# Attention phase on the vector engine: the token-major transpose and reciprocal of the head outputs cut into steps placed between the row-maximum units

A Trainium2 kernel in raw Bass, reviewed for correctness before it was run.

## The reference

~~~python
import numpy as np
import jax
import jax.numpy as jnp
def _softmax(x, axis=-1):
    return jax.nn.softmax(x, axis=axis)
def _gelu(x):
    return jax.nn.gelu(x, approximate=True)
def _silu(x):
    return jax.nn.silu(x)
def _sigmoid(x):
    return jax.nn.sigmoid(x)
def _layernorm(x, axis=-1, eps=1e-05):
    m = jnp.mean(x, axis=axis, keepdims=True)
    v = jnp.var(x, axis=axis, keepdims=True)
    return (x - m) / jnp.sqrt(v + eps)
def _scatter_add(tgt, idx, src, axis=0):
    return tgt.at[idx].add(src)
def _segment_sum(src, seg, n):
    return jax.ops.segment_sum(src, seg, n)
kernel_name = 'mk_xattn_ffn_d1_seqx_r4_e438a9'
def setup_inputs(seed: int=0):
    np.random.seed(seed)
    _w = jnp.asarray
    def _rec_inputs():
        import jax
        import jax.numpy as jnp
        _rk = jax.random.key(seed)
        x = -1.394e-06 + 0.9999 * jax.random.normal(jax.random.fold_in(_rk, 1), (8, 512, 256), jnp.float32)
        _lenS = 512 - jax.random.randint(jax.random.fold_in(_rk, 7), (8,), 0, max(1, 512 // 4) + 1, jnp.int32)
        _lenS2 = 512 - jax.random.randint(jax.random.fold_in(_rk, 8), (8,), 0, max(1, 512 // 4) + 1, jnp.int32)
        _ctx_1024P = jax.random.normal(jax.random.fold_in(_rk, 11), (8, 16, 256), jnp.float32)
        _ctx_1024c = jax.random.dirichlet(jax.random.fold_in(_rk, 511), 0.3 * jnp.ones((16,), jnp.float32), (8, 512))
        _ctx_1024t = jnp.einsum('bsk,bkd->bsd', _ctx_1024c, _ctx_1024P)
        _ctx_1024t = _ctx_1024t * jax.lax.rsqrt(jnp.mean(jnp.square(_ctx_1024t)) + 1e-12) * 0.953939
        ctx_1024 = -0.000292821 + 1.00034 * (_ctx_1024t + 0.3 * jax.random.normal(jax.random.fold_in(_rk, 611), (8, 512, 256), jnp.float32))
        return (x, ctx_1024)
    x, ctx_1024 = _rec_inputs()
    def _L0_xattn_setup():
        import jax, jax.numpy as jnp
        import numpy as np
        NUM_HEADS = 16
        D_MODEL = 256
        LN_EPS = 1e-05
        key = jax.random.key(seed)
        ks = jax.random.split(key, 10)
        B, S, D = (2, 512, D_MODEL)
        s = 1.0 / np.sqrt(D)
        return {'encoded': jax.random.normal(ks[0], (B, S, D), jnp.float32), 'decoded': jax.random.normal(ks[1], (B, S, D), jnp.float32), 'Wq': jax.random.normal(ks[2], (D, D), jnp.float32) * s, 'bq': jax.random.normal(ks[3], (D,), jnp.float32) * s, 'Wk': jax.random.normal(ks[4], (D, D), jnp.float32) * s, 'bk': jax.random.normal(ks[5], (D,), jnp.float32) * s, 'Wv': jax.random.normal(ks[6], (D, D), jnp.float32) * s, 'bv': jax.random.normal(ks[7], (D,), jnp.float32) * s, 'gamma': jnp.ones((D,), jnp.float32), 'beta': jnp.zeros((D,), jnp.float32)}
    _L0_xattn_all = _L0_xattn_setup()
    _L0_xattn_in = {k: v for k, v in _L0_xattn_all.items() if k in ('Wq', 'bq', 'Wk', 'bk', 'Wv', 'bv', 'gamma', 'beta')}
    del _L0_xattn_all
    def _L0_ffn_setup():
        import jax, jax.numpy as jnp
        import numpy as np
        B, S, H, E = (2, 2048, 256, 8)
        SCALE = 0.5
        key = jax.random.key(seed)
        k1, k2 = jax.random.split(key)
        x = jax.random.normal(k1, (B, S, H), dtype=jnp.float32)
        gate_w = jax.random.normal(k2, (E, H), dtype=jnp.float32) * 0.02
        coeff = SCALE * (1.0 + 0.05 * jnp.arange(E, dtype=jnp.float32))
        expert_w = coeff[:, None, None] * jnp.eye(H, dtype=jnp.float32)
        return {'x': x, 'gate_w': gate_w, 'expert_w': expert_w}
    _L0_ffn_all = _L0_ffn_setup()
    _L0_ffn_in = {k: v for k, v in _L0_ffn_all.items() if k in ('gate_w', 'expert_w')}
    del _L0_ffn_all
    return {'x': x, 'ctx_1024': ctx_1024, 'L0_xattn_Wq': _L0_xattn_in['Wq'], 'L0_xattn_bq': _L0_xattn_in['bq'], 'L0_xattn_Wk': _L0_xattn_in['Wk'], 'L0_xattn_bk': _L0_xattn_in['bk'], 'L0_xattn_Wv': _L0_xattn_in['Wv'], 'L0_xattn_bv': _L0_xattn_in['bv'], 'L0_xattn_gamma': _L0_xattn_in['gamma'], 'L0_xattn_beta': _L0_xattn_in['beta'], 'L0_ffn_gate_w': _L0_ffn_in['gate_w'], 'L0_ffn_expert_w': _L0_ffn_in['expert_w']}
def reference(x, ctx_1024, L0_xattn_Wq, L0_xattn_bq, L0_xattn_Wk, L0_xattn_bk, L0_xattn_Wv, L0_xattn_bv, L0_xattn_gamma, L0_xattn_beta, L0_ffn_gate_w, L0_ffn_expert_w):
    import jax
    import jax.numpy as jnp
    def _L0_xattn_ref(encoded, decoded, Wq, bq, Wk, bk, Wv, bv, gamma, beta):
        import jax, jax.numpy as jnp
        import numpy as np
        NUM_HEADS = 16
        D_MODEL = 256
        LN_EPS = 1e-05
        B, Sq, D = decoded.shape
        H = NUM_HEADS
        dh = D // H
        q = decoded @ Wq.T + bq
        k = encoded @ Wk.T + bk
        v = encoded @ Wv.T + bv
        q = q.reshape(B, Sq, H, dh).transpose(0, 2, 1, 3)
        k = k.reshape(B, -1, H, dh).transpose(0, 2, 1, 3)
        v = v.reshape(B, -1, H, dh).transpose(0, 2, 1, 3)
        qk = jnp.einsum('bhqd,bhkd->bhqk', q, k)
        qk = jnp.where(jnp.isnan(qk), -jnp.inf, qk)
        attn = jax.nn.softmax(qk, axis=-1)
        attn = jnp.where(jnp.isnan(attn), 0.0, attn)
        v = jnp.where(jnp.isnan(v), 0.0, v)
        z = jnp.einsum('bhqk,bhkd->bhqd', attn, v)
        z = z.reshape(B, Sq, D)
        x = z + decoded
        mu = jnp.mean(x, axis=-1, keepdims=True)
        var = jnp.var(x, axis=-1, keepdims=True)
        return (x - mu) * jax.lax.rsqrt(var + LN_EPS) * gamma + beta
    def _L0_ffn_ref(x, gate_w, expert_w):
        import jax, jax.numpy as jnp
        import numpy as np
        B, S, H, E = (2, 2048, 256, 8)
        SCALE = 0.5
        scores = jnp.einsum('bsh,eh->bse', x, gate_w)
        chosen = jnp.argmax(scores, axis=-1)
        onehot = jax.nn.one_hot(chosen, gate_w.shape[0], dtype=x.dtype)
        expert_out = jnp.einsum('bsh,efh->bsef', x, expert_w)
        return x + jnp.einsum('bsef,bse->bsf', expert_out, onehot)
    x = x + _L0_xattn_ref(ctx_1024, _layernorm(x, axis=-1), L0_xattn_Wq, L0_xattn_bq, L0_xattn_Wk, L0_xattn_bk, L0_xattn_Wv, L0_xattn_bv, L0_xattn_gamma, L0_xattn_beta)
    x = x + _L0_ffn_ref(_layernorm(x, axis=-1), L0_ffn_gate_w, L0_ffn_expert_w)
    return x
_drawn_inputs = setup_inputs
def setup_inputs(seed=0):
    import zlib
    import numpy as np
    out = dict(_drawn_inputs(seed))
    spreads = {'L0_xattn_gamma': (1.0, 0.2), 'L0_xattn_beta': (0.0, 0.1)}
    factors = {}
    for name, (base, spread) in spreads.items():
        noise = np.random.default_rng([zlib.crc32(name.encode()), seed]).standard_normal(out[name].shape)
        drawn = base * np.exp(spread * noise) if base else spread * noise
        out[name] = jnp.asarray(drawn.astype(out[name].dtype))
    for name, factor in factors.items():
        out[name] = (out[name] * factor).astype(out[name].dtype)
    return out
~~~

## The kernel before

This version passed the check below.

Parts that the change does not touch are left out, as marked.

~~~python
from contextlib import ExitStack
import concourse.bass as bass
from concourse import mybir
P = 128
F32 = mybir.dt.float32
F32R = mybir.dt.float32r
BF16 = mybir.dt.bfloat16
ALU = mybir.AluOpType
ACT = mybir.ActivationFunctionType
AX_X = mybir.AxisListType.X
H = 16
EPS = 1e-5
Q_BLOCKS = (1, 0, 1, 0, 0, 2)
K_BLOCKS = (0, 1, 1, 0, 2, 0)
Q_STORED = (1, 0, 2)
K_STORED = (2, 0, 1, 0)
Q_PAIRS = (0, 0, 1)
K_PAIRS = (1, 2, 0)
NBLK = len(Q_BLOCKS)
def xattn_ffn_kernel(nc: bass.Bass, x, ctxT, WqT, bq, WkT, bk, WvT, bv, gamma, beta, gateT, expertT, identity_in, out):
    B, S, D = x.shape
    DH = D // H
    TT = S // P
    KC = D // P
    E = gateT.shape[1]
    HG = 4
    NG = H // HG
    GALL = B * NG
    HH = H // KC
    ROWS = NBLK * DH
    SROWS = ROWS + 3
    NT = B * TT
    LOADS = 16
    with ExitStack() as ctx:
        def sb(name, shape, dt=F32):
            return ctx.enter_context(nc.sbuf_tensor(name, shape, dt))
        def sem(name):
            return ctx.enter_context(nc.semaphore(name))
# ... lines 39 to 52 left out
        NE = E * D
# ... lines 54 to 66 left out
        k_op = sb("k_op", [P, H, S], BF16)
        v_aug = sb("v_aug", [P, 2, TT, HG, 2 * DH])
        zT = sb("zT", [P, 2, S])
        zt = sb("zt", [P, 2, DH, 2 * DH])
        z_sb = sb("z_sb", [P, 2, DH, DH])
        row_max = sb("row_max", [P, 2, 32])
        maxT = sb("maxT", [P, 2, 32])
        shift = sb("shift", [P, 2, 32])
        recip = sb("recip", [P, 2, DH])
        shift_parts = sb("shift_parts", [P, 2, 3, 32], BF16)
        shift_rest = sb("shift_rest", [P, 2, 32])
# ... lines 78 to 81 left out
        ps = ctx.enter_context(nc.psum_tensor("ps", [P, 8, 512], F32))
# ... lines 83 to 96 left out
        xn = [take(TT * D).rearrange("p (t d) -> p t d", t=TT),
              zT[:, :, :].rearrange("p j (a d) -> p (j a) d", d=D)]
        wk_lo, wv_lo, wq_lo = [
            nc.alloc_sbuf_tensor_at(name, [P, KC, D], F32R, offset=w_offset + 4 * KC * D * i)[:, :, :]
# ... lines 101 to 125 left out
        op_scr = nc.dram_tensor("op_scr", [B, 2, KC, len(K_STORED) * DH, HH * S], BF16, kind="Internal").ap()
        sh_scr = nc.dram_tensor("sh_scr", [2, 3, P, 32], BF16, kind="Internal").ap()
# ... lines 128 to 166 left out
        STORES = (len(Q_STORED) * LOADS, len(K_STORED) * LOADS)
        op_loaded = [sem(f"op_loaded{g}") for g in range(NG)]
        OP_LOADS = (len(Q_PAIRS) + len(K_PAIRS)) * LOADS
# ... lines 170 to 182 left out
        pv_done = sem("pv_done")
        zT_done = sem("zT_done")
        zt_done = sem("zt_done")
        recip_done = sem("recip_done")
        z_done = sem("z_done")
        y_done = sem("y_done")
        experts_in = sem("experts_in")
# ... lines 190 to 213 left out
        EARLY = 3
        MIX = E - 2
# ... lines 216 to 219 left out
        ST_BANKS = (0, 1, 7)
        ST_BATCH = NG * HG * TT
        def st_bank(n):
            return ps[:, ST_BANKS[n % 3], :]
        def st_before(n):
            return n - 2 if n >= 3 else max(m for m in range(-ST_BATCH, 0) if (m + ST_BATCH) % 3 == n % 3) + 1
        def mx_bank(G, n):
            if known(G) and G == 0:
                first = 2 if n == 0 or n % 2 else 0
            else:
                first = 4 - 2 * (n % 2)
            return ps[:, first:first + 2, :]
        ZT_BANK = 6
# ... lines 233 to 238 left out
        def _(sp):
# ... lines 240 to 259 left out
            def store_parts(n, j, side):
                sp.wait_ge(lo_done[side], n + 1)
                sp.wait_ge(mid_done[side], n + 1)
                for i, part in reversed(list(enumerate((Q_STORED, K_STORED)[side]))):
                    sp.dma_start(op_scr[n, side, :, DH * i:DH * (i + 1), :].rearrange("m r (h s) -> (r h) m s", s=S),
                                 parts[j][:, side, part, :, :]).then_inc(op_stored[side][j], LOADS)
            def phase1(p):
# ... lines 267 to 279 left out
            def load_op(b, g):
                m, h0 = g * HG // HH, g * HG % HH
                for side, dst, pairs in ((0, q_op, Q_PAIRS), (1, k_op, K_PAIRS)):
                    for i, start in enumerate(pairs):
                        sp.dma_start(dst[2 * DH * i:2 * DH * (i + 1), HG * g:HG * (g + 1), :],
                                     op_scr[b, side, m, DH * start:DH * (start + 2), h0 * S:(h0 + HG) * S].rearrange(
                                         "r (h s) -> r h s", s=S)).then_inc(op_loaded[g], LOADS)
            def load_shift(G, g, store):
# ... lines 288 to 309 left out
            def phase2(b):
# ... lines 311 to 313 left out
                for g in range(NG):
                    G = NG * b + g
                    if not (known(G) and G + 3 >= GALL):
                        if not (known(G) and G == 0):
                            sp.wait_ge(st_ready, HG * TT * G)
                        load_op(b + (g + 3) // NG, (g + 3) % NG)
                    if not (known(G) and G + 1 >= GALL):
                        load_shift(G + 1, (g + 1) % NG, True)
            for_batches(sp, phase2)
            sp.wait_ge(st_ready, HG * TT * (GALL - 2))
            for j in range(2):
                sp.dma_start(x_res[j], x_t[j]).then_inc(x_res_in[j], LOADS)
# ... lines 326 to 328 left out
            def phase3(pair, last):
                for j in range(2):
                    T = 2 * pair + j
# ... lines 332 to 343 left out
        def _(pool):
# ... lines 345 to 392 left out
            def add_z(G, tile, i):
                pool.wait_ge(recip_done, G + 1)
                nc.gpsimd.tensor_tensor(z_sb[:, i, :, :], zt[:, i, :, 0:DH],
                                        recip[:, i, :].rearrange("p (c a) -> p c a", a=1).broadcast_to([P, DH, DH]),
                                        ALU.mult).then_inc(z_done, 1)
                pool.wait_ge(z_done, G + 1)
                y = normed[:, tile, :].rearrange("p (c d) -> p c d", d=DH)
                nc.gpsimd.tensor_tensor(y, y, z_sb[:, i, :, :], ALU.add).then_inc(y_done, 1)
            def phase2(b):
                for g in range(NG):
                    G = NG * b + g
                    if not (known(G) and G < 2):
                        pool.wait_ge(pv_done, G - 1)
                    nc.gpsimd.tensor_copy(v_aug[:, g % 2, :, :, 0:DH],
                                          v_all[:, b, :, HG * DH * g:HG * DH * (g + 1)].rearrange("p t (h d) -> p t h d", d=DH)
                                          ).then_inc(v_aug_done, 1)
                    if not (known(G) and G + 1 >= GALL):
                        low_shift(G + 1, (g + 1) % 2)
                    if not (known(G) and G < 2):
# ... lines 412 to 438 left out
            make_x1(1, 1, 0)
            add_z(GALL - 2, GALL - 2, 0)
            start_sum(0, 0)
            make_x1(2, 0, 1)
            def phase3(p):
                for j in range(2):
                    T = 2 * p + j
# ... lines 446 to 449 left out
                    if known(T) and T == 0:
                        add_z(GALL - 1, GALL - 1, 1)
                    finish_sum(T, j, p)
            phase3(0)
# ... lines 454 to 458 left out
        def _(act):
# ... lines 460 to 471 left out
                act.wait_ge(rest_done[side], KC * (n + 1))
                nc.scalar.activation(parts[j][:, side, 1, :, :], rest[:, side, :, :], ACT.Copy).then_inc(mid_done[side], 1)
            def high_shift(G, i):
                act.wait_ge(maxT_ready, G + 1)
                if not (known(G) and G < 2):
                    act.wait_ge(sh_stored, LOADS * (G - 1))
                nc.scalar.activation(shift_parts[:, i, 0, :], maxT[:, i, :], ACT.Copy, scale=-1.0).then_inc(sh_hi, 1)
                nc.scalar.activation(shift[:, i, :], maxT[:, i, :], ACT.Copy, scale=-1.0).then_inc(shift_set, 1)
            def high_ctx(n, j, p):
                act.wait_ge(ctx_loaded[j], LOADS * (p + 1))
                if not (known(n) and n < 2):
                    act.wait_ge(v_ready, n - 1)
                nc.scalar.activation(ctx_hi[j], ctx_in[j], ACT.Copy).then_inc(ctx_high, 1)
            nc.scalar.activation(std[:, 0, 0:1], eps[:, 0:1], ACT.Copy).then_inc(std_done, 1)
            act.wait_ge(wk_in, LOADS)
            nc.scalar.activation(wk_hi, wk, ACT.Copy).then_inc(w_high, 1)
            high_ctx(0, 0, 0)
            take_std(0, 0)
            act.wait_ge(wv_in, LOADS)
            nc.scalar.activation(wv_hi, wv, ACT.Copy).then_inc(w_high, 1)
            act.wait_ge(wq_in, LOADS)
            nc.scalar.activation(wq_hi, wq, ACT.Copy).then_inc(w_high, 1)
            act.wait_ge(bias_k_in, LOADS)
            act.wait_ge(bias_q_in, LOADS)
            def phase1(p):
                for j in range(2):
                    n = 2 * p + j
                    last = known(n) and n == B - 1
                    if not last:
                        high_ctx(n + 1, 1 - j, p + j)
                    high_parts(n, j, p, 1, k_ready, 4, bias_k)
                    act.wait_ge(xT_ready, n + 1)
                    nc.scalar.activation(xnT_hi, ps[:, 0:KC, :], ACT.Copy).then_inc(xnT_high, 1)
                    if not last:
                        take_std(n + 1, 1 - j)
                    if not (known(n) and n == 0):
                        middle_part(n - 1, 1 - j, 0)
                    middle_part(n, j, 1)
                    act.wait_ge(xn_done, n + 1)
                    nc.scalar.activation(normed[:, bass.ds(TT * n, TT), :], xn[j], ACT.Copy).then_inc(xn_kept, 1)
                    high_parts(n, j, p, 0, q_ready, 4 if last else 2, bias_q)
            phase1(0)
            with act.Fori(1, B // 2 - 1) as p:
                phase1(p)
            phase1(B // 2 - 1)
            middle_part(B - 1, 1, 0)
            high_shift(0, 0)
            def e_take_std(r, n=2):
                act.wait_ge(e_var, r + 1)
                if not (known(r) and r == 0):
                    act.wait_ge(e_rstd, r)
                nc.scalar.activation(std[:, 0, 0:n], mv[:, 0, 0:n, 1], ACT.Sqrt, bias=eps[:, 0:1]).then_inc(e_std, 1)
            def take_zT(G, i):
                act.wait_ge(pv_done, G + 1)
                if not (known(G) and G < 2):
                    act.wait_ge(zt_done, G - 1)
                elif G == 0:
                    act.wait_ge(xn_kept, B)
                nc.scalar.activation(zT[:, i, :], ps[:, ZT_BANK, :], ACT.Copy).then_inc(zT_done, 1)
            def phase2(b):
                for g in range(NG):
                    G = NG * b + g
                    for h in range(HG):
                        for kt in range(TT):
                            n = HG * TT * G + TT * h + kt
                            act.wait_ge(st_ready, n + 1)
                            if h == 0 and kt == 0 and known(G) and G == 1:
                                for side in range(2):
                                    for j in range(2):
                                        act.wait_ge(op_stored[side][j], STORES[side] * (B // 2))
                            if h == 0 and kt == 0 and not (known(G) and G < 2):
                                act.wait_ge(pv_done, G - 1)
                            nc.scalar.activation(probs[:, g % 2, h, kt, :], st_bank(TT * (HG * g + h) + kt), ACT.Exp).then_inc(exp_done, 1)
                            if h == 1 and kt == 0 and not (known(G) and G + 1 >= GALL):
                                high_shift(G + 1, (g + 1) % 2)
                    if not (known(G) and G < 1):
                        take_zT(G - 1, (g + 1) % 2)
                    if known(G) and G == GALL - 3:
                        e_take_std(0, EARLY)
            for_batches(act, phase2)
            def take_xfT(T, j):
                act.wait_ge(xfT_ready, T + 1)
                if not (known(T) and T < 2):
                    act.wait_ge(expert_ready, (E // 2) * (T - 1))
                nc.scalar.activation(xfT[j], ps[:, 4, 0:D].rearrange("p (c s) -> p c s", c=KC), ACT.Copy).then_inc(xfT_whole, 1)
                act.wait_ge(xfT_whole, T + 1)
                nc.scalar.activation(xfT_hi[:, j, :, :], xfT[j], ACT.Copy).then_inc(xfT_high, 1)
            def scale_last(T, j):
                act.wait_ge(best_done, 4 * (T + 1))
                if not (known(T) and T < 2):
                    act.wait_ge(sum_done, 3 * (T - 1))
                act.wait_ge(expert_ready, (E // 2) * (T + 1))
                for e in range(2):
                    nc.scalar.activation(scaled[j][:, e, :], ps[:, E // 2 - 1, e * D:(e + 1) * D], ACT.Copy,
                                         scale=chosen[j][:, MIX + e:MIX + e + 1]).then_inc(scaled_done, 1)
            e_take_std(1)
            take_xfT(0, 0)
            take_zT(GALL - 1, 1)
            def phase3(p):
                for j in range(2):
                    T = 2 * p + j
                    if not (known(T) and T + 1 >= NT):
                        e_take_std(T + 2)
                        take_xfT(T + 1, 1 - j)
                    scale_last(T, j)
            phase3(0)
            with act.Fori(1, NT // 2 - 1) as p:
                phase3(p)
            phase3(NT // 2 - 1)
        @block.vector
        def _(dve):
# ... lines 583 to 591 left out
            def norm_batch(n, j):
                dve.wait_ge(std_done, n + 2)
                nc.vector.reciprocal(rstd[:, j, :], std[:, j, :]).then_inc(rstd_done, 1)
                dve.wait_ge(rstd_done, n + 1)
                dve.wait_ge(var_done, n + 1)
# ... lines 597 to 603 left out
            def take_rest(n, j, side, bank, bias):
# ... lines 605 to 607 left out
                for m in range(KC):
                    dve.wait_ge(hi_done[side], KC * n + m + 1)
                    nc.vector.scalar_tensor_tensor(rest[:, side, m, :], ps[:, bank + m, :], bias[:, m:m + 1],
                                                   parts[j][:, side, 0, m, :], ALU.add, ALU.subtract).then_inc(rest_done[side], 1)
            def row_maxima(G, i, unit):
                dve.wait_ge(scores_ready, 2 * HG * G + unit + 1)
                nc.vector.reduce_max(row_max[:, i, 2 * unit:2 * unit + 2], mx_bank(G, unit), AX_X).then_inc(max_done, 1)
            def transpose_max(G, i):
                dve.wait_ge(max_done, 2 * HG * (G + 1))
                if not (known(G) and G < 2):
                    dve.wait_ge(shift_set, G - 1)
                nc.vector.transpose(maxT[:, i, :], row_max[:, i, :]).then_inc(maxT_ready, 1)
            def low_weight(i, w, w_hi, w_lo):
                dve.wait_ge(w_high, i + 1)
                nc.vector.tensor_tensor(w_lo, w, w_hi.bitcast(F32), ALU.subtract).then_inc(w_low, 1)
            low_weight(0, wk, wk_hi, wk_lo)
            dve.wait_ge(ctx_loaded[0], LOADS)
            dve.wait_ge(ctx_high, 1)
            nc.vector.tensor_tensor(ctx_lo[0], ctx_in[0], ctx_hi[0].bitcast(F32), ALU.subtract).then_inc(ctx_low, 1)
            batch_stats(0, 0, 0)
            low_weight(1, wv, wv_hi, wv_lo)
            norm_batch(0, 0)
            low_weight(2, wq, wq_hi, wq_lo)
            dve.wait_ge(bias_k_in, LOADS)
            dve.wait_ge(bias_v_in, LOADS)
            dve.wait_ge(bias_q_in, LOADS)
            def phase1(p):
                for j in range(2):
                    n = 2 * p + j
                    last = known(n) and n == B - 1
                    def first_max(*units):
                        if last:
                            for unit in units:
                                row_maxima(0, 0, unit)
                    if last:
                        dve.wait_ge(consts_set, 4 + E)
                    else:
                        batch_stats(n + 1, 1 - j, p + j)
                    if not (known(n) and n == 0):
                        take_rest(n - 1, 1 - j, 0, 2, bias_q)
                    first_max(0)
                    take_rest(n, j, 1, 4, bias_k)
                    dve.wait_ge(xT_ready, n + 1)
                    dve.wait_ge(xnT_high, n + 1)
                    nc.vector.tensor_tensor(xnT_lo, ps[:, 0:KC, :], xnT_hi.bitcast(F32), ALU.subtract).then_inc(xnT_low, 1)
                    first_max(1)
                    if not last:
                        norm_batch(n + 1, 1 - j)
                    dve.wait_ge(v_ready, n + 1)
                    for i in range(2):
                        ins = nc.vector.tensor_tensor(v_all[:, n, 2 * i:2 * i + 2, :],
                                                      ps[:, 6 + i, :].rearrange("p (t d) -> p t d", t=2),
                                                      bias_v[:, :].rearrange("p (a d) -> p a d", a=1).broadcast_to([P, 2, D]), ALU.add)
                    ins.then_inc(v_done, 1)
                    first_max(2, 3, 4)
                    if last:
                        take_rest(n, j, 0, 4, bias_q)
                    first_max(*range(5, 2 * HG))
            phase1(0)
            with dve.Fori(1, B // 2 - 1) as p:
                phase1(p)
            phase1(B // 2 - 1)
            transpose_max(0, 0)
            def token_major(G, i):
                dve.wait_ge(zT_done, G + 1)
                if not (known(G) and G < 2):
                    dve.wait_ge(z_done, G - 1)
                nc.vector.transpose(zt[:, i, :, :], zT[:, i, :].rearrange("p (a c) -> p c a", c=DH)).then_inc(zt_done, 1)
                dve.wait_ge(zt_done, G + 1)
                nc.vector.reciprocal(recip[:, i, :], zt[:, i, :, DH]).then_inc(recip_done, 1)
            for unit in range(2 * HG):
                row_maxima(1, 1, unit)
            source = {0: lambda T, j: normed[:, T, :], 1: lambda T, j: x1[j]}
            def gather_stats(slots, count):
                dve.wait_ge(e_stats, count)
                carry_wait_dve()
                for i in slots:
                    ins = nc.vector.bn_aggr(mv[:, 0, i, :], bn[:, 0, i, :])
                ins.then_inc(e_var, 1)
            def invert_std(r, n):
                dve.wait_ge(e_std, r + 1)
                nc.vector.reciprocal(rstd[:, 0, 0:n], std[:, 0, 0:n]).then_inc(e_rstd, 1)
            def apply_norm(i, T, j, slot):
                if i == 0:
                    if not (known(T) and T < 2):
                        dve.wait_ge(x1_done, T - 1)
                elif not (known(T) and T < 2):
                    dve.wait_ge(even_set, T - 1)
                    dve.wait_ge(xfT_ready, T - 1)
                nc.vector.tensor_scalar((u, xf)[i][j], source[i](T, j), mv[:, 0, slot, 0:1], rstd[:, 0, slot:slot + 1],
                                        ALU.subtract, ALU.mult).then_inc((u_done, xf_done)[i], 1)
            def two_norms(r, a, b, between):
                todo = [(i, t) for i, t in ((0, a), (1, b)) if t is not None]
                dve.wait_ge(x1_done, b[0] + 1)
                for i, t in todo:
                    nc.vector.bn_stats(bn[:, 0, i, :], source[i](*t)).then_inc(e_stats, 1)
                between[0]()
                gather_stats([i for i, _ in todo], NT + r if a is None else 2 * r + 2)
                between[1]()
                invert_std(r, 2)
                dve.wait_ge(e_rstd, r + 1)
                dve.wait_ge(e_var, r + 1)
                for i, t in reversed(todo):
                    apply_norm(i, *t, i)
            def phase2(b):
                for g in range(NG):
                    G = NG * b + g
                    for unit in range(2 * HG):
                        if not (known(G) and G + 2 >= GALL):
                            row_maxima(G + 2, g % 2, unit)
                        if unit == 0 and not (known(G) and G + 1 >= GALL):
                            transpose_max(G + 1, (g + 1) % 2)
                        if unit == 2 and not (known(G) and G < 2):
                            token_major(G - 2, g % 2)
                    if known(G) and G == GALL - 4:
                        dve.wait_ge(y_done, EARLY)
                        for T in range(EARLY):
                            nc.vector.bn_stats(bn[:, 0, T, :], normed[:, T, :]).then_inc(e_stats, 1)
                        gather_stats(range(EARLY), EARLY)
                    if known(G) and G == GALL - 2:
                        dve.wait_ge(experts_in, LOADS)
                        nc.vector.tensor_copy(experts_hi[:, :, :], experts).then_inc(experts_cut, 1)
                        invert_std(0, EARLY)
                        dve.wait_ge(e_rstd, 1)
                        dve.wait_ge(st_ready, HG * TT * (GALL - 2))
                        apply_norm(0, 0, 0, 0)
                        apply_norm(0, 1, 1, 1)
            for_batches(dve, phase2)
            dve.wait_ge(experts_cut, 1)
            dve.wait_ge(v_aug_done, GALL)
            nc.vector.tensor_tensor(experts_lo[:, :, :], experts, experts_hi[:, :, :].bitcast(F32), ALU.subtract).then_inc(experts_ready, 1)
            def choose(T, j, step):
                score = ps[:, 5, 0:E]
                if step == 0:
                    dve.wait_ge(gate_ready, T + 1)
                    nc.vector.reduce_max(best, score, AX_X).then_inc(best_done, 1)
                elif step == 1:
                    dve.wait_ge(best_done, 4 * T + 1)
                    nc.vector.scalar_tensor_tensor(tied, score, best, rank_weight[:, :], ALU.is_equal, ALU.mult).then_inc(best_done, 1)
                elif step == 2:
                    dve.wait_ge(best_done, 4 * T + 2)
                    nc.vector.reduce_max(first, tied, AX_X).then_inc(best_done, 1)
                else:
                    if not (known(T) and T < 2):
                        dve.wait_ge(scaled_done, 2 * (T - 1))
                    dve.wait_ge(best_done, 4 * T + 3)
                    nc.vector.tensor_scalar(chosen[j], rank_weight[:, :], first, None, ALU.is_equal).then_inc(best_done, 1)
            def mix(T, j, e):
                if e == 0:
                    dve.wait_ge(best_done, 4 * T + 4)
                    dve.wait_ge(even_set, T + 1)
                if e % 2 == 0:
                    dve.wait_ge(expert_ready, (E // 2) * T + e // 2 + 1)
                if e >= 2:
                    dve.wait_ge(mix_done, MIX * T + e - 1)
                out_e = ps[:, e // 2, (e % 2) * D:(e % 2 + 1) * D]
                if e == 1:
                    if not (known(T) and T < 2):
                        dve.wait_ge(sum_done, 3 * (T - 1))
                    nc.vector.tensor_scalar(odd[j], out_e, chosen[j][:, e:e + 1], None, ALU.mult).then_inc(mix_done, 1)
                else:
                    total = (even, odd)[e % 2][j]
                    nc.vector.scalar_tensor_tensor(total, out_e, chosen[j][:, e:e + 1], total, ALU.mult, ALU.add).then_inc(mix_done, 1)
            def low_xfT(T, j):
                dve.wait_ge(xfT_high, T + 1)
                if not (known(T) and T < 2):
                    dve.wait_ge(expert_ready, (E // 2) * (T - 1))
                nc.vector.tensor_tensor(xfT_lo[:, j, :, :], xfT[j],
                                        xfT_hi[:, j, :, :].bitcast(F32), ALU.subtract).then_inc(xfT_low, 1)
            apply_norm(0, 2, 0, 2)
            dve.wait_ge(x1_done, 1)
            nc.vector.bn_stats(bn[:, 0, 1, :], x1[0]).then_inc(e_stats, 1)
            gather_stats([1], EARLY + 1)
            token_major(GALL - 2, 0)
            invert_std(1, 2)
            dve.wait_ge(e_rstd, 2)
            dve.wait_ge(e_var, 2)
            apply_norm(1, 0, 0, 1)
            low_xfT(0, 0)
            dve.wait_ge(y_done, GALL - 4)
            def phase3(p):
                for j in range(2):
                    T = 2 * p + j
                    def early():
                        choose(T, j, 0)
                        choose(T, j, 1)
                    def middle():
                        choose(T, j, 2)
                        choose(T, j, 3)
                    def late():
                        mix(T, j, 0)
                        mix(T, j, 1)
                    if known(T) and T + 1 >= NT:
                        early(), middle(), late()
                        for e in range(2, MIX):
                            mix(T, j, e)
                    else:
                        a = None if known(T) and T + 3 >= NT else (T + 3, 1 - j)
                        two_norms(T + 2, a, (T + 1, 1 - j), [early, middle])
                        late()
                        low_xfT(T + 1, 1 - j)
                        mix(T, j, 2)
                        mix(T, j, 3)
                        mix(T, j, 4)
                        mix(T, j, 5)
                    if known(T) and T == 0:
                        token_major(GALL - 1, 1)
            phase3(0)
            dve.wait_ge(y_done, GALL)
            with dve.Fori(1, NT // 2 - 2) as p:
                phase3(p)
            phase3(NT // 2 - 2)
            phase3(NT // 2 - 1)
        @block.tensor
        def _(pe):
            def thirds(dst, pairs):
                for n, (l, r) in enumerate(pairs):
                    ins = nc.tensor.matmul(dst, l, r, start=(n == 0), stop=(n == len(pairs) - 1))
                return ins
            batch_of = {}
            def G_batch(G):
                return G // NG if known(G) else batch_of["b"]
            def G_pair(G):
                return G // 2 + 1 if known(G) else 2 * batch_of["b"] + batch_of["g"] // 2 + 1
            def score_unit(G, g, h, half):
                for qt in (2 * half, 2 * half + 1):
                    score(G, g, h, qt)
            def score(G, g, h, qt):
                unit = 2 * h + qt // 2
                if qt % 2 == 0:
                    if h == 0 and qt == 0:
                        b = G_batch(G)
                        pe.wait_ge(op_loaded[g], OP_LOADS * (b + 1))
                    if known(G) and G == 0:
                        if unit == 0:
                            pe.wait_ge(rest_done[0], KC * (B - 1))
                        elif unit == 2:
                            pe.wait_ge(xnT_low, B)
                        else:
                            pe.wait_ge(max_done, max(unit - 1, 1))
                    else:
                        pe.wait_ge(max_done, 2 * HG * G + unit - 1)
                hd = HG * g + h
                ins = nc.tensor.matmul(mx_bank(G, unit)[:, qt % 2, :], q_op[0:ROWS, hd, qt * P:(qt + 1) * P], k_op[0:ROWS, hd, :],
                                       start=True, stop=True)
                if qt % 2:
                    ins.then_inc(scores_ready, 1)
            def phase1(p):
                for j in range(2):
                    n = 2 * p + j
                    first = known(n) and n == 0
                    last = known(n) and n == B - 1
                    def first_max(*units):
                        if last:
                            for unit in units:
                                score_unit(0, 0, unit // 2, unit % 2)
                    if first:
                        pe.wait_ge(w_low, 1)
                        pe.wait_ge(w_high, 1)
                    pe.wait_ge(ctx_high, n + 1)
                    pe.wait_ge(ctx_low, n + 1)
                    if not first:
                        pe.wait_ge(rest_done[1], KC * n)
                    for m in range(KC):
                        cols = slice(m * P, (m + 1) * P)
                        ins = thirds(ps[:, 4 + m, :], [(w[:, c, cols], t[:, c, :]) for c in range(KC) for w, t in (
                            (wk_hi, ctx_hi[j]), (wk_lo, ctx_hi[j]), (wk_hi, ctx_lo[j]))])
# ... lines 875 to 885 left out
                    if first:
                        pe.wait_ge(w_low, 2)
                        pe.wait_ge(w_high, 2)
                    else:
                        pe.wait_ge(v_done, n)
                    for t in range(TT):
                        rows = slice(t * P, (t + 1) * P)
                        ins = thirds(ps[:, 6 + t // 2, (t % 2) * D:(t % 2 + 1) * D], [(x[:, c, rows], w[:, c, :]) for c in range(KC) for x, w in (
                            (ctx_hi[j], wv_hi), (ctx_lo[j], wv_hi), (ctx_hi[j], wv_lo))])
# ... lines 895 to 905 left out
                    for m in range(KC):
                        cols = slice(m * P, (m + 1) * P)
                        ins = thirds(ps[:, (4 if last else 2) + m, :], [(w[:, c, cols], t[:, c, :]) for c in range(KC) for w, t in (
                            (wq_hi, xnT_hi), (wq_lo, xnT_hi), (wq_hi, xnT_lo))])
                    ins.then_inc(q_ready, 1)
# ... lines 911 to 928 left out
            def attend(G, i, kt):
                if kt == 0:
                    pe.wait_ge(v_aug_done, G + 1)
                    if not (known(G) and G == 0):
                        pe.wait_ge(zT_done, G)
                pe.wait_ge(exp_done, HG * TT * G + (HG - 1) * TT + kt + 1)
                for h in range(HG):
                    ins = nc.tensor.matmul(ps[2 * DH * h:2 * DH * (h + 1), ZT_BANK, :], v_aug[:, i, kt, h, :],
                                           probs[:, i, h, kt, :], start=(kt == 0), stop=(kt == TT - 1),
                                           tile_position=(0, 2 * DH * h))
                if kt == TT - 1:
                    ins.then_inc(pv_done, 1)
            for h in range(HG):
                for half in range(2):
                    score_unit(1, 1, h, half)
            def phase2(b):
                for g in range(NG):
                    G = NG * b + g
                    def mx(h, half, second):
                        if not (known(G) and G + 2 >= GALL):
                            batch_of["b"] = b + (g + 2) // NG
                            score(G + 2, (g + 2) % NG, h, 2 * half + second)
                    def st(h, kt):
                        batch_of["b"], batch_of["g"] = b, g
# ... lines 953 to 984 left out
            def expert_pair(T, j, i):
# ... lines 986 to 988 left out
                if not (known(T) and T == 0):
                    if i < MIX // 2:
                        pe.wait_ge(mix_done, MIX * (T - 1) + 2 * i + 2)
                    else:
                        pe.wait_ge(scaled_done, 2 * T)
                halves(T, j, ps[:, i, :], slice(2 * D * i, 2 * D * (i + 1))).then_inc(expert_ready, 1)
            for kt in range(TT):
                if kt == TT - 1:
                    pe.wait_ge(max_done, 2 * HG * GALL)
                    transpose_xf(0, 0)
                attend(GALL - 1, 1, kt)
            pe.wait_ge(exp_done, HG * TT * GALL)
            pe.wait_ge(gate_in, LOADS)
            pe.wait_ge(experts_ready, 1)
            pe.wait_ge(experts_cut, 1)
            gates(0, 0)
            def phase3(p):
                for j in range(2):
                    T = 2 * p + j
# ... lines 1008 to 1018 left out
def kernel(x, ctx_1024, L0_xattn_Wq, L0_xattn_bq, L0_xattn_Wk, L0_xattn_bk, L0_xattn_Wv, L0_xattn_bv,
# ... lines 1020 to 1023 left out
    D = x.shape[-1]
    dh = D // H
    half = P // dh
    order = np.array([(m * half + p % half) * dh + p // half for m in range(D // P) for p in range(P)])
    c = np.ascontiguousarray
    arrays = {
# ... lines 1030 to 1044 left out
    args = [nc.dram_tensor(f"in_{k}", a.shape, mybir.dt.from_np(a.dtype), kind="ExternalInput").ap() for k, a in arrays.items()]
    out = nc.dram_tensor("out_0", x.shape, F32, kind="ExternalOutput").ap()
# ... lines 1047 to 1050 left out
~~~

## The change

The vector engine turns each group's attention output from head-major `zT` into token-major `zt`, then takes the reciprocal of the softmax sums. The change splits that work into two half transposes and one reciprocal, issued after row-maximum units 2, 3 and 4 of a group, so that no single long instruction holds up the maxima that the score matmuls wait for. `zt_done` now counts two per group, and the waits on it are scaled to match. Outside the group loop `whole_token_major` runs the three steps in a row.

~~~diff
--- before.py
+++ after.py
@@ -523,9 +523,9 @@
                 nc.scalar.activation(std[:, 0, 0:n], mv[:, 0, 0:n, 1], ACT.Sqrt, bias=eps[:, 0:1]).then_inc(e_std, 1)
             def take_zT(G, i):
                 act.wait_ge(pv_done, G + 1)
                 if not (known(G) and G < 2):
-                    act.wait_ge(zt_done, G - 1)
+                    act.wait_ge(zt_done, 2 * (G - 1))
                 elif G == 0:
                     act.wait_ge(xn_kept, B)
                 nc.scalar.activation(zT[:, i, :], ps[:, ZT_BANK, :], ACT.Copy).then_inc(zT_done, 1)
             def phase2(b):
@@ -667,17 +667,22 @@
             with dve.Fori(1, B // 2 - 1) as p:
                 phase1(p)
             phase1(B // 2 - 1)
             transpose_max(0, 0)
-            def token_major(G, i):
-                dve.wait_ge(zT_done, G + 1)
-                if not (known(G) and G < 2):
-                    dve.wait_ge(z_done, G - 1)
-                nc.vector.transpose(zt[:, i, :, :], zT[:, i, :].rearrange("p (a c) -> p c a", c=DH)).then_inc(zt_done, 1)
-                dve.wait_ge(zt_done, G + 1)
-                nc.vector.reciprocal(recip[:, i, :], zt[:, i, :, DH]).then_inc(recip_done, 1)
-            for unit in range(2 * HG):
-                row_maxima(1, 1, unit)
+            def token_major(G, i, step):
+                if step < 2:
+                    if step == 0:
+                        dve.wait_ge(zT_done, G + 1)
+                        if not (known(G) and G < 2):
+                            dve.wait_ge(z_done, G - 1)
+                    half = slice(step * DH // 2, (step + 1) * DH // 2)
+                    nc.vector.transpose(zt[:, i, half, :], zT[:, i, :].rearrange("p (a c) -> p c a", c=DH)[:, half]).then_inc(zt_done, 1)
+                else:
+                    dve.wait_ge(zt_done, 2 * (G + 1))
+                    nc.vector.reciprocal(recip[:, i, :], zt[:, i, :, DH]).then_inc(recip_done, 1)
+            def whole_token_major(G, i):
+                for step in range(3):
+                    token_major(G, i, step)
             source = {0: lambda T, j: normed[:, T, :], 1: lambda T, j: x1[j]}
             def gather_stats(slots, count):
                 dve.wait_ge(e_stats, count)
                 carry_wait_dve()
@@ -716,10 +721,10 @@
                         if not (known(G) and G + 2 >= GALL):
                             row_maxima(G + 2, g % 2, unit)
                         if unit == 0 and not (known(G) and G + 1 >= GALL):
                             transpose_max(G + 1, (g + 1) % 2)
-                        if unit == 2 and not (known(G) and G < 2):
-                            token_major(G - 2, g % 2)
+                        if 2 <= unit <= 4 and not (known(G) and G < 2):
+                            token_major(G - 2, g % 2, unit - 2)
                     if known(G) and G == GALL - 4:
                         dve.wait_ge(y_done, EARLY)
                         for T in range(EARLY):
                             nc.vector.bn_stats(bn[:, 0, T, :], normed[:, T, :]).then_inc(e_stats, 1)
@@ -777,9 +782,9 @@
             apply_norm(0, 2, 0, 2)
             dve.wait_ge(x1_done, 1)
             nc.vector.bn_stats(bn[:, 0, 1, :], x1[0]).then_inc(e_stats, 1)
             gather_stats([1], EARLY + 1)
-            token_major(GALL - 2, 0)
+            whole_token_major(GALL - 2, 0)
             invert_std(1, 2)
             dve.wait_ge(e_rstd, 2)
             dve.wait_ge(e_var, 2)
             apply_norm(1, 0, 0, 1)
@@ -810,9 +815,9 @@
                         mix(T, j, 3)
                         mix(T, j, 4)
                         mix(T, j, 5)
                     if known(T) and T == 0:
-                        token_major(GALL - 1, 1)
+                        whole_token_major(GALL - 1, 1)
             phase3(0)
             dve.wait_ge(y_done, GALL)
             with dve.Fori(1, NT // 2 - 2) as p:
                 phase3(p)
~~~

## The check

The check is the build for the chip, then a run in the instruction-level simulator with its race detector on. The run must end, and the outputs must be finite and agree with the reference within bounds. The ways it can end:

A. it passes
B. a data race: two accesses to the same memory (SBUF, PSUM or DRAM) that nothing orders, a PSUM bank conflict among them
C. a semaphore race: a wait that different increments can meet, or an increment or clear that is not ordered with a wait and can change what the wait sees
D. deadlock or hang: instructions wait on each other for ever, whether the build finds the cycle, the simulator stops, or the run times out
E. NaN or inf turns up in an output or on the way
F. wrong values: finite, but they differ from the reference by more than the check allows
G. a read of memory that was never written or still holds another tile's data, or an access out of bounds
H. the build refuses the kernel: no space, an operand or instruction that the hardware rules do not allow, or a check of the builder such as low-precision accumulation
I. the chip stops the program with an error

## The review, before the run

**Row maxima of group 1: the place that deserves the least trust.** The hunk that rewrites `token_major` also deletes the two lines after it, `for unit in range(2 * HG): row_maxima(1, 1, unit)`. No added line puts them back, and the hunk offsets (+5 from there on) leave no room for them elsewhere.

The remaining producers of `max_done` are these:
- `first_max` in the last batch of phase 1 calls `row_maxima(0, 0, unit)` for units 0 to 7, giving 8 increments.
- `row_maxima(G + 2, g % 2, unit)` in phase 2 starts at group 2.

Group 1 therefore has no producer.

On the tensor engine nothing changed. Before phase 2 it runs `score_unit(1, 1, h, half)` for all eight units. Each one waits with `pe.wait_ge(max_done, 2 * HG * G + unit - 1)`, where 2·HG = 8:
- Unit 0 needs 7 and unit 1 needs 8. Both are met, and `scores_ready` goes from 8 to 10.
- Unit 2 needs 9, but `max_done` stands at 8.

The vector engine goes from `transpose_max(0, 0)` to phase 2 with G = 0. Its first instruction is `row_maxima(2, 0, 0)`, which waits for `scores_ready` ≥ 2·4·2 + 0 + 1 = 17. The count is 10, and only `score` raises it.

The tensor engine waits for the vector engine at 9 and the vector engine waits for the tensor engine at 17. Neither can move. Scalar then waits for `st_ready`, which the tensor engine signals only in its own phase 2. Pool and SP stall behind the shift parts. The run cannot end.

**Could something else fail sooner?** Up to the stall, every engine runs a prefix of the version that passed. The edited `take_zT`, the half transposes and the reciprocal all come later. No new access runs before the stall, so no new race, NaN or unwritten read should come first.

**`zt_done` counts: safe.** Each group adds two. `take_zT(G)` reuses `zT[:, i]` last read by group G−2, whose second half brings the count to 2(G−1), matching `act.wait_ge(zt_done, 2 * (G - 1))`. The reciprocal waits for 2(G+1), so both halves have landed. No other wait on `zt_done` is visible.

**Reuse of `zt` and `recip`: safe.** Step 0 waits for `z_done` ≥ G−1, which pool's multiply for G−2 raises after reading both. Steps 1 and 2 follow in the same vector stream. `add_z` waits for `recip_done` ≥ G+1, still one per group.

**Step placement: safe.** Units 2, 3 and 4 map to steps 0, 1 and 2 of group G−2, each called once. The unit loop still runs in the last two groups, where `row_maxima` is skipped. The last two groups go through `whole_token_major`.

**Shapes: safe.** With DH = 16 the halves are 0:8 and 8:16 of dimension c. Input and output are both [128, 8, 32], so whole 32×32 blocks are transposed and their union is the old access. The slice `[:, half]` leaves the last dimension unindexed, a small build risk.

**Numerics.** The split changes no arithmetic. If the stall were absent, group 1 would use `row_max` without its maxima, but that is never reached.

Chances: A 2%, B 1%, C 1%, D 92%, E 0.5%, F 1%, G 1%, H 1%, I 0.5%.

Forecast: D

## The result

The version deadlocked.

~~~text
DeadlockException: Deadlock detected!
simulate(): machine quiescent with 53 timeline(s) still parked — deadlock:
  core 0 I-1321: parked on SemWait { wait: SyncWait { sync_type: semaphore, id: 159, ant_name: Some("st_ready"), wait_mode: sem_ge_imm, wait_value: Some(1), wait_reg: None }, receive_overhead_ns: 8 }
  core 0 I-1323: parked on DeviceAcquire { device: Engine { engine: Activation, component: WAIT_STAGE }, role: OTHER, parts: DeviceParts { mask: 65535, mode: 0 } }
  core 0 I-1325: parked on DeviceAcquire { device: Engine { engine: Activation, component: WAIT_STAGE }, role: OTHER, parts: DeviceParts { mask: 65535, mode: 0 } }
  core 0 I-1327: parked on DeviceAcquire { device: Engine { engine: Activation, component: WAIT_STAGE }, role: OTHER, parts: DeviceParts { mask: 65535, mode: 0 } }
  core 0 I-1329: parked on DeviceAcquire { device: Engine { engine: Activation, component: WAIT_STAGE }, role: OTHER, parts: DeviceParts { mask: 65535, mode: 0 } }
  core 0 I-1331: parked on DeviceAcquire { device: Engine { engine: Activation, component: WAIT_STAGE }, role: OTHER, parts: DeviceParts { mask: 65535, mode: 0 } }
  core 0 I-1332: parked on DeviceAcquire { device: Engine { engine: Activation, component: WAIT_STAGE }, role: OTHER, parts: DeviceParts { mask: 65535, mode: 0 } }
  core 0 I-1334: parked on DeviceAcquire { device: Engine { engine: Activation, component: WAIT_STAGE }, role: OTHER, parts: DeviceParts { mask: 65535, mode: 0 } }
  core 0 I-1336: parked on DeviceAcquire { device: Engine { engine: Activation, component: WAIT_STAGE }, role: OTHER, parts: DeviceParts { mask: 65535, mode: 0 } }
  core 0 I-1344: parked on DeviceAcquire { device: Engine { engine: Activation, component: ISSUE_QUEUE }, role: OTHER, parts: DeviceParts { mask: 65535, mode: 0 } }
  core 0 I-2401: parked on SemWait { wait: SyncWait { sync_type: semaphore, id: 148, ant_name: Some("scores_ready"), wait_mode: sem_ge_imm, wait_value: Some(17), wait_reg: None }, receive_overhead_ns: 7 }
  core 0 I-2403: parked on DeviceAcquire { device: Engine { engine: DVE, component: WAIT_STAGE }, role: OTHER, parts: DeviceParts { mask: 65535, mode: 0 } }
  core 0 I-2405: parked on DeviceAcquire { device: Engine { engine: DVE, component: WAIT_STAGE }, role: OTHER, parts: DeviceParts { mask: 65535, mode: 0 } }
  core 0 I-2407: parked on DeviceAcquire { device: Engine { engine: DVE, component: WAIT_STAGE }, role: OTHER, parts: DeviceParts { mask: 65535, mode: 0 } }
  core 0 I-2409: parked on DeviceAcquire {
~~~

## The repair

A later version passed the same check. Against the failing version:

~~~diff
--- before.py
+++ after.py
@@ -676,18 +676,20 @@
                             dve.wait_ge(z_done, G - 1)
                     half = slice(step * DH // 2, (step + 1) * DH // 2)
                     nc.vector.transpose(zt[:, i, half, :], zT[:, i, :].rearrange("p (a c) -> p c a", c=DH)[:, half]).then_inc(zt_done, 1)
                 else:
                     dve.wait_ge(zt_done, 2 * (G + 1))
                     nc.vector.reciprocal(recip[:, i, :], zt[:, i, :, DH]).then_inc(recip_done, 1)
             def whole_token_major(G, i):
                 for step in range(3):
                     token_major(G, i, step)
+            for unit in range(2 * HG):
+                row_maxima(1, 1, unit)
             source = {0: lambda T, j: normed[:, T, :], 1: lambda T, j: x1[j]}
             def gather_stats(slots, count):
                 dve.wait_ge(e_stats, count)
                 carry_wait_dve()
                 for i in slots:
                     ins = nc.vector.bn_aggr(mv[:, 0, i, :], bn[:, 0, i, :])
                 ins.then_inc(e_var, 1)
             def invert_std(r, n):
                 dve.wait_ge(e_std, r + 1)
~~~

## Why

The change deletes two lines that do not belong to the work it splits. They stood right after the old `token_major`:

`for unit in range(2 * HG):`
`    row_maxima(1, 1, unit)`

They were the only code that took the row maxima of group 1. `row_maxima` is called elsewhere only as `row_maxima(0, 0, unit)` in the last batch of phase 1 and as `row_maxima(G + 2, g % 2, unit)` in phase 2, which begins at group 2. The tensor engine still scores group 1 and still waits for its maxima.

With HG = 4, each group has 2·HG = 8 units. In code order:

1. At the end of phase 1 the vector engine takes the eight maxima of group 0, so `max_done` is 8. The tensor engine has raised `scores_ready` to 8. The vector engine then runs `transpose_max(0, 0)`, which needs 8.
2. Before its phase 2 the tensor engine runs `score_unit(1, 1, h, half)` for units 0 to 7. Each unit waits with `pe.wait_ge(max_done, 2 * HG * G + unit - 1)`. Unit 0 needs 7 and unit 1 needs 8, so both run and `scores_ready` reaches 10. Unit 2 needs 9 and stops.
3. With the two lines gone, the vector engine's next instruction is `row_maxima(2, 0, 0)`, the first of phase 2. It waits for `scores_ready` at 2·4·2 + 0 + 1 = 17. The seventeenth increment is the first unit of group 2, which the tensor engine issues only after all of group 1.

The vector engine therefore waits for the tensor engine at 17. The tensor engine waits for the vector engine at 9, and that ninth increment now comes only after the vector engine's wait for 17.

The tool's message agrees: I-2401 is parked on `scores_ready` with `wait_value: Some(17)`, and vector instructions are queued at the wait stage behind it. I-1321 is parked on `st_ready` with `wait_value: Some(1)`. That is scalar's first wait in phase 2, n = 0, after `high_shift(0, 0)`. Scalar is a victim of the cycle and not part of it.

The repair adds the same two lines back after `whole_token_major`. The function definitions issue no instructions, so the loop again stands between `transpose_max(0, 0)` and phase 2. Unit 0 of group 1 now brings `max_done` to 9 and releases unit 2. The two engines go on in this way until `scores_ready` is 16. The tensor engine then enters phase 2, and its first unit of group 2, which needs `max_done` at 15, supplies the 17.

This cures the fault and does not merely quiet the check. The maxima of group 1 feed `transpose_max(1, 1)` and so the softmax shift of that group. Lowering the waits instead would have let the scores go on over maxima that nobody took (not run).

The rest of the change has nothing to do with the deadlock. The wait `2 * (G - 1)` on `zt_done`, the three steps of `token_major`, their places at units 2 to 4 and both `whole_token_major` calls stand unchanged in the version that passed.

The printed message breaks off before any tensor-engine entry, so the stop at `max_done` 9 is counted from the code and not read from the tool. No run above shows whether the split makes the kernel faster.

## On a chip

The fault would hang a chip too, since two engines would wait for semaphore counts that no instruction can still supply. This rests on the waits in the code and on the Trainium skill's page "Debugging Trainium Hangs", which names unsatisfiable semaphore waits as a cause of hangs and says that an execute which outlives its time limit comes back as `NRT_TIMEOUT` or as status 1204. It was not run on a chip.

## The review in hindsight

The review was right, and it gave the two numbers that close the cycle: 9 on `max_done` and 17 on `scores_ready`. The tool then printed the 17, and `st_ready` was where the review placed scalar.

The deciding step was to read the removed lines of the hunk as carefully as the added ones. It saw that the deleted loop was no part of `token_major`, and it used the hunk offsets to rule out that the loop had moved to a place not shown. Listing every remaining producer of `max_done` then left group 1 without one.

Its safety lines on `zt_done`, `zt`, `recip` and the step placement are borne out, since all that code is in the passing version. The build risk it noted for `[:, half]` did not come about either.

## What to carry to other kernels

When a function is rewritten in a diff, check each removed line for statements that merely stood next to it, such as a priming loop that runs once before the main loop. For every semaphore, list the producers that remain and count them group by group against the waits on the other engines. In a software pipeline that works two groups ahead, check that the first groups still have their own prologue on both the producing and the consuming engine.
